# A change to a kernel

A Trainium2 kernel in raw Bass. Each change is traced through the code before it is run; then its result is given, and at the end why.

## The inputs

From the reference program:

~~~python
kernel_name = 'mk_gnn_ffn_d1_gnn_r32_4f9da9'
~~~

The reference program's inputs, by name, type and shape:

~~~text
x: float32 [3125, 256]
src: int32 [53125]
dst: int32 [53125]
L0_gnn_W_self: float32 [256, 256]
L0_gnn_W_neigh: float32 [256, 256]
L0_gnn_b: float32 [256]
L0_ffn_gate_w: float32 [256, 16]
L0_ffn_gate_b: float32 [16]
L0_ffn_w1: float32 [16, 256, 512]
L0_ffn_b1: float32 [16, 512]
L0_ffn_w2: float32 [16, 512, 256]
L0_ffn_b2: float32 [16, 256]
L0_ffn_gamma: float32 [256]
L0_ffn_beta: float32 [256]
~~~

## The kernel

This version passes the check below. Parts that the changes do not touch are left out, as marked.

~~~python
import concourse.bass as bass
from concourse import mybir
from contextlib import ExitStack
N = 3125
D = 256
E = 53125
NEXP = 16
F = 512
EPS = 1e-5
P = 128
KC = D // P
FC = F // P
BT = 125
NB = N // BT
GB = 5
NG = NB // GB
GT = GB * BT
ET = -(-E // P)
TPR = 8
ER = ET // TPR
ETP = ET + 8
QT = 4
QR = 4
RING = QT * QR
NIT = ET // RING
LAG = 2
AGGW = N + P + 9
FAR = 1.0e6
NWIN = -(-N // P)
WSS = 16.0
WS1 = 16.0
WS2 = 64.0
NITEM = NEXP + (2 * N - NEXP) // P
SKIP = 1 << 20
ARENA = 7680
NTHR = -(-N // P)
FETCH_AHEAD = 6
def build(nc, x, src, dst, w_self, w_neigh, gnn_b, gate_w, gate_b, w1, b1, w2, b2, gamma, beta, out):
    f32, f16, i32, u32 = mybir.dt.float32, mybir.dt.float16, mybir.dt.int32, mybir.dt.uint32
    ALU = mybir.AluOpType
    ACT = mybir.ActivationFunctionType
    AX = mybir.AxisListType
    ctx = ExitStack()
    with ctx:
        def sb(name, shape, dt=f32):
            return ctx.enter_context(nc.sbuf_tensor(name, shape, dt))
        def sem(name):
            return ctx.enter_context(nc.semaphore(name))
        def dram(name, shape, dt=f32):
            return nc.dram_tensor(name, shape, dt, kind="Internal").ap()
        h_tab = dram("h_tab", [N, 2 * D], f16)
# ... lines 52 to 56 left out
        AGG = sb("AGG", [P, KC + 1, AGGW])
        ident = sb("ident", [P, P])
        ident16 = sb("ident16", [P, P], f16)
        iota = sb("iota", [P, P])
        iotap = sb("iotap", [P, 1])
# ... lines 62 to 66 left out
        ws = sb("ws", [P, 2, KC, D], f16)
        wn = sb("wn", [P, KC, D])
        gw = sb("gw", [P, KC, NEXP])
        brow = sb("brow", [1, D])
        gb_b = sb("gb_b", [BT, NEXP])
        beta_b = sb("beta_b", [BT, D])
        b1T = sb("b1T", [P, NEXP * FC])
        need = sb("need", [1, ER + 1])
# ... lines 75 to 82 left out
        irregular = sb("irregular", [1, 1], i32)
        arena = sb("arena", [P, ARENA])
        at = [0]
        def part(words):
            a = at[0]
            at[0] += words
            assert at[0] <= ARENA, at[0]
            return arena[:, a:a + words]
        pro = W2[:, :, :, :, :].rearrange("p e s c f -> p (e s c f)").bitcast(f32)
        X = pro[0:BT, 0:NB * D].rearrange("p (b d) -> p b d", d=D)
        H = pro[0:BT, NB * D:2 * NB * D].rearrange("p (b d) -> p b d", d=D)
        pr1 = W1[:, :, :, :, :].rearrange("p e s c f -> p (e s c f)").bitcast(f32)
        H16 = pr1[0:BT, 0:NB * D].bitcast(f16).rearrange("p (b a d) -> p b a d", a=2, d=D)
        o = NB * D
        L = TPR * P
        srow = pr1[0:ER, o:o + L].bitcast(i32)
        drow = pr1[0:ER, o + L:o + 2 * L].bitcast(i32)
        drow2 = pr1[0:ER, o + 2 * L:o + 3 * L].bitcast(i32)
        srowf = pr1[0:ER, o + 3 * L:o + 4 * L]
        drowf = pr1[0:ER, o + 4 * L:o + 5 * L]
        drowf2 = pr1[0:ER, o + 5 * L:o + 6 * L]
        o += 6 * L
        wsf = pr1[:, o:o + KC * D].rearrange("p (k d) -> p k d", d=D)
        b1rows = pr1[0:NEXP * FC, o + KC * D:o + KC * D + P]
        o += KC * D + P
        stats0 = pr1[0:BT, o:o + NB * 6].rearrange("p (b s) -> p b s", s=6)
        mv0 = pr1[0:BT, o + 200:o + 200 + NB * 2].rearrange("p (b s) -> p b s", s=2)
        rstd0 = pr1[0:BT, o + 260:o + 260 + NB]
        tmp0 = [pr1[0:BT, a:a + NB] for a in (o + 290, o + 320)]
        bmin = pr1[0:ER, o + 350:o + 351]
        bmax = pr1[0:ER, o + 351:o + 352]
        bad = pr1[0:ER, o + 352:o + 353]
        badf = pr1[0:1, o + 353:o + 354]
        lateness = pr1[0:1, o + 354:o + 355]
        late_row = pr1[0:1, o + 360:o + 360 + ER]
        wnf = pr1[:, o + 420:o + 420 + KC * D].rearrange("p (k d) -> p k d", d=D)
        assert o + 420 + KC * D <= NEXP * 2 * KC * F // 2
        msg = part(RING * D).bitcast(f16).rearrange("p (q u a d) -> p q u a d", u=QT, a=2, d=D)
        oh = part(2 * QT * P // 2).bitcast(f16).rearrange("p (h u c) -> p h u c", u=QT, c=P)
        wstg1 = W1[:, NEXP - 1, :, :, :].rearrange("p s c f -> p (s c f)").bitcast(f32)
        wstg2 = W2[:, NEXP - 1, :, :, :].rearrange("p s c f -> p (s c f)").bitcast(f32)
        srcT = part(ET).bitcast(i32)
        relT = part(ETP)
        base_row = part(ER).bitcast(i32)
# ... lines 127 to 139 left out
        BK = NB * 2
        CH = BK // NG
# ... lines 142 to 145 left out
        AFTER_GT = N + 1
        ag = [AFTER_GT]
        def spare(words):
            a = ag[0]
            ag[0] += words
            assert ag[0] <= (KC + 1) * AGGW, ag[0]
            return agg_f[:, a:a + words]
# ... lines 153 to 181 left out
        WPLACE = 2 * KC * F + 4 * FC * D
# ... lines 183 to 195 left out
        Z = [z.rearrange("p (b k d) -> p b k d", k=2, d=D) for z in late[0:NG]]
        late = late[NG:]
        Y = [late[c // 2][:, c % 2 * GB * D:(c % 2 + 1) * GB * D].rearrange("p (b d) -> p b d", d=D) for c in range(NG)]
# ... lines 199 to 207 left out
        PS = ctx.enter_context(nc.psum_tensor("PS", [P, 8, 512], f32))
# ... lines 209 to 221 left out
        p_sum = [PS[0:BT, 3 * s:3 * s + 3, :].rearrange("p n (h d) -> p (n h) d", d=D) for s in range(2)]
        const_loaded = sem("const_loaded")
        consts_made = sem("consts_made")
        edges_loaded = sem("edges_loaded")
        edge_pads = sem("edge_pads")
        x_loaded = [sem(f"x_loaded{c}") for c in range(NG)]
        h_made = sem("h_made")
        h_hi = sem("h_hi")
        h_lo = sem("h_lo")
        h_lo_dve = sem("h_lo_dve")
        flag_ready = sem("flag_ready")
        fb_staged = sem("fb_staged")
        fb_gathered = [sem(f"fb_gathered{u}") for u in range(TPR)]
# ... lines 235 to 238 left out
        h_stored = sem("h_stored")
        dve_step = sem("dve_step")
        waits_passed = sem("waits_passed")
        rows_ready = sem("rows_ready")
        edge_T = sem("edge_T")
        edge_out = sem("edge_out")
# ... lines 245 to 315 left out
        out_last = sem("out_last")
        out_stored = sem("out_stored")
        out_b = out.rearrange("(c b p) d -> c p b d", p=BT, b=GB)
        POOL_LOW = 3
        BANKED = [slice(b, min(b + 2, GB)) for b in range(0, GB, 2)]
        x_b = x.rearrange("(c b p) d -> c p b d", p=BT, b=GB)
        h_b = h_tab.rearrange("(c b p) d -> c p b d", p=BT, b=GB)
        DMA = 16
        def carry(engine):
            engine.sem_inc(waits_passed, 1)
        def counted_link(engine, signal, base):
            n = [0]
            def link(ins, alone=False):
                n[0] += 1
                ins.then_inc(signal, 1)
                engine.wait_ge(signal, base + n[0])
                if alone:
                    carry(engine)
            return link, n
        def rsqrt(v, link, var, tmp, y):
            link(v.tensor_scalar(tmp[0], var, EPS, None, ALU.add))
            link(v.tensor_scalar(tmp[1].bitcast(i32), tmp[0].bitcast(i32), 1, None, ALU.logical_shift_right))
            link(v.tensor_scalar(y.bitcast(i32), tmp[1].bitcast(i32), -1.0, float(0x5F3759DF), ALU.mult, ALU.add))
            for _ in range(3):
                link(v.scalar_tensor_tensor(tmp[1], y, -0.5, y, ALU.mult, ALU.mult))
                link(v.tensor_tensor(tmp[1], tmp[1], tmp[0], ALU.mult))
                link(v.scalar_tensor_tensor(y, tmp[1], 1.5, y, ALU.add, ALU.mult))
        def run_item(job, n, ahead, m):
            k = n + ahead
            if m is not None:
                job(k % 4, m + k // 4)
            elif 0 <= k < NITEM:
                job(k % 4, k // 4)
        block = ctx.enter_context(nc.Block())
        SPANS = [(0, LAG, "both", None), (LAG, LAG + 1, "both", "first"), (LAG + 1, NEXP - 1, "both", "block"),
                 (NEXP - 1, NEXP, "last w1", "block"), (NEXP, NIT - 1, None, "block"), (NIT - 1, NIT, None, "last")]
        LATE = [(1, LAG + 1, "both", False, False), (LAG + 1, LAG + 2, "both", True, False),
                (LAG + 2, NEXP, "both", True, True), (NEXP, NEXP + 1, "last w1", True, True), (NEXP + 1, NIT, None, True, True)]
        @block.sync
        def _(sp):
            full = ER - 1
            rest = E - full * L
            sp.wait_ge(edge_pads, 3)
            for t, a in ((srow, src), (drow, dst), (drow2, dst)):
                sp.dma_start(t[0:full, :], a[0:full * L].rearrange("(r c) -> r c", c=L)).then_inc(edges_loaded, DMA)
                sp.dma_start(t[full:ER, 0:rest], a[full * L:E].rearrange("(r c) -> r c", r=1)).then_inc(edges_loaded, DMA)
            for c in range(NG):
                sp.dma_start(X[:, c * GB:(c + 1) * GB, :], x_b[c]).then_inc(x_loaded[c], DMA)
            for t, a in ((wsf, w_self.rearrange("(k p) d -> p k d", p=P)),
                         (wnf, w_neigh.rearrange("(k p) d -> p k d", p=P)),
                         (gw[:, :, :], gate_w.rearrange("(k p) e -> p k e", p=P)),
                         (brow[:, :], gnn_b.rearrange("(a d) -> a d", a=1)),
                         (gb_b[:, :], gate_b.rearrange("(a d) -> a d", a=1).to_broadcast([BT, NEXP])),
                         (beta_b[:, :], beta.rearrange("(a d) -> a d", a=1).to_broadcast([BT, D])),
                         (b1rows, b1.rearrange("e (c f) -> (e c) f", f=P))):
                sp.dma_start(t, a).then_inc(const_loaded, DMA)
            for c in range(NG):
                if c < POOL_LOW:
                    sp.wait_ge(h_lo, c + 1)
                else:
                    sp.wait_ge(h_lo_dve, c - POOL_LOW + 1)
                sp.dma_start(h_b[c], H16[:, c * GB:(c + 1) * GB, :, :].rearrange("p b a d -> p b (a d)")).then_inc(h_stored, DMA)
            sp.wait_ge(h_stored, NG * DMA)
            sp.wait_ge(edge_out, 6)
            sp.sem_inc(w1_lo, 1)
            sp.sem_inc(w2_lo, 1)
            sp.sem_inc(hT_made, 1)
# ... lines 383 to 385 left out
            def block_load(j):
                sp.wait_ge(hT_made, j + 1)
                sp.dma_start(hx_h[0:BT, :, :], h_tab[bass.ds(j * BT, BT), :].rearrange("p (a d) -> p a d", a=2)).then_inc(hxh_loaded, DMA)
                sp.wait_ge(x1_made, j + 1)
                sp.dma_start(hx_x[0:BT, :], x[bass.ds(j * BT, BT), :]).then_inc(hxx_loaded, DMA)
            def block_store(j):
                sp.wait_ge(x1_ready, j + 1)
                sp.dma_start(xx_tab[bass.ds(j * BT, BT), :].rearrange("p (a d) -> p a d", a=2), xx[0:BT, :, :]).then_inc(xx_stored, DMA)
                sp.wait_ge(xt_lo, j + 1)
                carry(sp)
                sp.dma_start(xh_tab[bass.ds(j * BT, BT), :].rearrange("p (a d) -> p a d", a=2), xh[0:BT, :, :]).then_inc(xh_stored, DMA)
# ... lines 397 to 421 left out
            def xx_load(q):
                sp.dma_start(XX3[q][0:BT, :, :, :],
                             xx_tab[q * GT:(q + 1) * GT, :].rearrange("(b p) (a d) -> p b a d", p=BT, a=2)).then_inc(zx_loaded[q], DMA)
# ... lines 425 to 446 left out
        def _(pool):
            g = nc.gpsimd
            g.iota(iota[:, :], [[1, P]], base=0, channel_multiplier=0, allow_small_or_imprecise_dtypes=True).then_inc(consts_made, 1)
            g.iota(iotap[:, :], [[0, 1]], base=0, channel_multiplier=1, allow_small_or_imprecise_dtypes=True).then_inc(consts_made, 1)
            g.iota(need[0:1, 1:ER + 1], [[BT, NIT], [0, 2]], base=-BT * (LAG - 1), channel_multiplier=0,
                   allow_small_or_imprecise_dtypes=True).then_inc(consts_made, 1)
            g.memset(ident[:, :], 0.0).then_inc(consts_made, 1)
            g.memset(lower[:, :], 0.0).then_inc(consts_made, 1)
            g.memset(bias_one[:, :], WSS).then_inc(consts_made, 1)
            g.memset(ones16[:, :], 1.0).then_inc(consts_made, 1)
            pool.wait_ge(consts_made, 3)
            g.memset(need[0:1, 0:1], 0.0).then_inc(consts_made, 1)
            pool.wait_ge(consts_made, 8)
            g.affine_select(out=ident[:, :], in_=ident[:, :], compare_op=ALU.not_equal, fill=1.0,
                            base=0, pattern=[[-1, P]], channel_multiplier=1).then_inc(consts_made, 1)
            g.affine_select(out=lower[:, :], in_=lower[:, :], compare_op=ALU.is_ge, fill=1.0,
                            base=0, pattern=[[-1, BT]], channel_multiplier=1).then_inc(consts_made, 1)
            g.tensor_copy(iota16[:, :], iota[:, :]).then_inc(consts_made, 1)
            pool.wait_ge(consts_made, 11)
            g.tensor_copy(ident16[:, :], ident[:, :]).then_inc(consts_made, 1)
            g.tensor_copy(lower16[:, :], lower[:, :]).then_inc(consts_made, 1)
            pool.wait_ge(edges_loaded, 6 * DMA)
            g.tensor_copy(srowf, srow).then_inc(rows_ready, 1)
            g.memset(AGG[:, :, :], 0.0).then_inc(consts_made, 1)
            for c in range(POOL_LOW):
                bs = slice(c * GB, (c + 1) * GB)
                pool.wait_ge(h_hi, c + 1)
                g.tensor_tensor(H16[:, bs, 1, :], H[:, bs, :], H16[:, bs, 0, :], ALU.subtract).then_inc(h_lo, 1)
            pool.wait_ge(h_stored, NG * DMA)
            pool.wait_ge(flag_ready, 1)
            flag = pool.value_load(irregular[0:1, 0:1], min_val=0, max_val=1)
            with pool.If(flag == 1):
                with pool.Fori(0, NWIN) as w:
                    with pool.Fori(0, ER) as r:
                        pool.wait_ge(fb_staged, ER * w + r + 1)
                        carry(pool)
                        for j in range(TPR):
# ... lines 484 to 486 left out
            for q in range(NIT * QR):
                s = q % QR
                if q >= QR:
                    pool.wait_ge(quads_done, q + 1)
                for u in range(QT):
                    t = QT * q + u
# ... lines 493 to 510 left out
            def fetch(n):
                pool.wait_ge(x16_copied, n + 1)
                g.indirect_dma_start(xsr[:, n % 4, :].bitcast(f16), None, xh_tab[:, :],
                                     bass.IndirectOffsetOnAxis(ap=tok_of[:, n:n + 1], axis=0)).then_inc(xs_in[n % 4], DMA)
            def send(n):
                pool.wait_ge(yo_ready, n + 3)
                g.indirect_dma_start(z_tab[:, :], bass.IndirectOffsetOnAxis(ap=meta_of[:, n, 0:1].bitcast(i32), axis=0),
                                     yo[:, n % 4, :], None, bounds_check=2 * N - 1, oob_is_err=False).then_inc(yo_out[n % 4], DMA)
# ... lines 519 to 526 left out
            def add_x1(q):
                pool.wait_ge(scaled, q + 1)
                g.tensor_tensor(Y[q][0:BT, :, :], Y[q][0:BT, :, :], XX3[q][0:BT, :, 0, :], ALU.add).then_inc(out_ready, 1)
            def add_z(q):
                pool.wait_ge(zx_loaded[q], 2 * DMA)
                for bs in BANKED:
                    g.tensor_tensor(Z[q][0:BT, bs, 0, :], Z[q][0:BT, bs, 0, :], Z[q][0:BT, bs, 1, :], ALU.add).then_inc(z_added, 1)
            for q in range(NG - 1):
                add_z(q)
# ... lines 536 to 539 left out
        @block.scalar
        def _(act):
            a = nc.scalar
            act.wait_ge(edge_T, 1)
            a.activation(srcT[:, 0:ET].rearrange("p (r j) -> p j r", j=TPR), PS[:, 0:TPR, 0:ER], ACT.Copy).then_inc(edge_out, 1)
            a.activation(relT[:, 0:ET].rearrange("p (r j) -> p j r", j=TPR), PS[:, 0:TPR, P:P + ER], ACT.Copy).then_inc(edge_out, 1)
            a.activation(base_row[0:1, :], PS[0:1, 0, 2 * P:2 * P + ER], ACT.Copy).then_inc(edge_out, 1)
            a.activation(b1T[:, :], PS[:, 2, 2 * P:2 * P + NEXP * FC], ACT.Copy).then_inc(edge_out, 1)
            for c in range(NG):
                bs = slice(c * GB, (c + 1) * GB)
                act.wait_ge(h_made, c + 1)
                a.activation(H16[:, bs, 0, :], H[:, bs, :], ACT.Copy).then_inc(h_hi, 1)
            act.wait_ge(edge_out, 6)
            act.wait_ge(h_stored, NG * DMA)
            act.wait_ge(flag_ready, 1)
            flag = act.value_load(irregular[0:1, 0:1], min_val=0, max_val=1)
            with act.If(flag == 1):
                with act.Fori(0, NWIN) as w:
                    with act.Fori(0, ER) as r:
                        act.wait_ge(fb_done, ER * w + r + 1)
                        a.activation(stage[:, 0:2, :], srcT[:, bass.ds(TPR * r, TPR)].rearrange("p (h u) -> p h u", u=QT),
                                     ACT.Copy).then_inc(fb_staged, 1)
                act.wait_ge(fb_done, ER * NWIN + 1)
            def hT_out(j):
                act.wait_ge(hT_made, j + 2)
                a.activation(hT, p_hT[:, :, :, 0:BT], ACT.Copy).then_inc(hT_copied, 1)
            def xt_high(j):
                act.wait_ge(xt_made, j + 1)
                act.wait_ge(xh_stored, DMA * (j + 1))
                a.activation(xh[0:BT, 0, :], xx[0:BT, 1, :], ACT.Copy).then_inc(xt_hi, 1)
            def xtT_out(j):
                act.wait_ge(xtT_made, j + 1)
                a.activation(xtT, p_xT[:, :, 0:BT], ACT.Copy).then_inc(xtT_copied, 1)
            for lo, hi, weights, first, second in LATE:
                with act.Fori(lo, hi) as i:
# ... lines 575 to 605 left out
            def x_out(s, m):
                n = 4 * m + s
                act.wait_ge(x16_made, n + 1)
                act.wait_ge(l1_done, n + 1)
                a.activation(xT[:, s % 2, :, :, :], p_x16[s % 2], ACT.Copy).then_inc(x16_copied, 1)
            def relu(s, m):
                n = 4 * m + s
                act.wait_ge(l1_done, n + 3)
                act.wait_ge(w1_copied, n + 1)
                act.wait_ge(h_split, n + 1)
                for c in range(FC):
                    ins = a.activation(hr[:, s % 2, c * P:(c + 1) * P], p_h[s % 2][:, c * P:(c + 1) * P], ACT.Relu,
                                       bias=b1e[:, s % 2, c:c + 1], scale=1.0 / WS1)
                ins.then_inc(relu_done, 1)
            def high(s, m):
                n = 4 * m + s
                act.wait_ge(relu_done, n + 3)
                act.wait_ge(l2_done, n + 1)
                a.activation(hh[:, s % 2, :], hr[:, s % 2, :], ACT.Copy).then_inc(hi_split, 1)
            def weigh(s, m):
                n = 4 * m + s
                act.wait_ge(l2_done, n + 3)
                if m > 0:
                    act.wait_ge(yo_out[s], DMA * m)
                a.activation(yo[:, s, :], p_y[s % 2], ACT.Copy, scale=meta_of[:, n, 1:2]).then_inc(yo_ready, 1)
            act.wait_ge(items_ready, 1)
            act.sem_inc(relu_done, 2)
            act.sem_inc(yo_ready, 2)
            act.sem_inc(x16_copied, 4)
            def act_step(n, m=None):
                for job, ahead in ((x_out, 3), (relu, 2), (high, 2), (weigh, 0)):
                    run_item(job, n, ahead, m)
# ... lines 638 to 646 left out
        @block.tensor
        def _(pe):
            t = nc.tensor
            pe.wait_ge(consts_made, 14)
            pe.wait_ge(rows_ready, 3)
            for j in range(TPR):
                t.transpose(PS[:, j, 0:ER], srowf[:, j * P:(j + 1) * P], ident[0:ER, 0:ER])
                t.transpose(PS[:, j, P:P + ER], drowf[:, j * P:(j + 1) * P], ident[0:ER, 0:ER])
            t.transpose(PS[0:1, 0, 2 * P:2 * P + ER], bmin, ident[0:ER, 0:ER])
            t.transpose(PS[0:1, 1, 2 * P:2 * P + ER], bad, ident[0:ER, 0:ER])
            pe.wait_ge(const_loaded, 7 * DMA)
            ins = t.transpose(PS[:, 2, 2 * P:2 * P + NEXP * FC], b1rows, ident[0:NEXP * FC, 0:NEXP * FC])
            ins.then_inc(edge_T, 1)
            pe.wait_ge(edge_out, 6)
            pe.sem_inc(quads_done, QR)
            def tile_sums(bank, s, u, h, first, last):
                p = p_agg[bank]
                for k in range(KC):
                    for a in range(2):
                        t.matmul(p[:, k, :], msg[:, s, u, a, k * P:(k + 1) * P], oh[:, h, u, :],
                                 start=(first and a == 0), stop=(last and a == 1))
                return t.matmul(p[:, KC, :], ones16[:, :], oh[:, h, u, :], start=first, stop=last)
            pe.wait_ge(flag_ready, 1)
            flag = pe.value_load(irregular[0:1, 0:1], min_val=0, max_val=1)
            with pe.If(flag == 1):
# ... lines 672 to 679 left out
            def turn_h(j):
                pe.wait_ge(hxh_loaded, DMA * (j + 1))
                for a in range(2):
                    for k in range(KC):
                        ins = t.transpose(p_hT[:, a, k, 0:BT], hx_h[0:BT, a, k * P:(k + 1) * P], ident16[0:BT, 0:BT])
                ins.then_inc(hT_made, 1)
            def x1_sum(j):
                pe.wait_ge(hT_copied, j + 1)
                pe.wait_ge(x1_made, j + 1)
                t.matmul(p_x1, bias_one[:, :], brow[:, :], start=True, stop=False)
                for ha, wa in ((0, 0), (1, 0), (0, 1)):
                    for k in range(KC):
                        t.matmul(p_x1, hT[:, ha, k, :], ws[:, wa, k, :], start=False, stop=False)
                pe.wait_ge(mean_made, j + 1)
                for k in range(KC):
                    ins = t.matmul(p_x1, meanT[:, k, :], wn[:, k, :], start=False, stop=(k == KC - 1))
                ins.then_inc(x1_summed, 1)
            def turn_xt(j):
                pe.wait_ge(xt_made, j + 1)
                for k in range(KC):
                    ins = t.transpose(p_xT[:, k, 0:BT], xx[0:BT, 1, k * P:(k + 1) * P], ident[0:BT, 0:BT])
                ins.then_inc(xtT_made, 1)
            def gate(j):
                pe.wait_ge(xtT_copied, j + 1)
                for k in range(KC):
                    ins = t.matmul(p_lg, xtT[:, k, :], gw[:, k, :], start=(k == 0), stop=(k == KC - 1))
                ins.then_inc(logits, 1)
# ... lines 707 to 749 left out
            def turn(s, m):
                n = 4 * m + s
                pe.wait_ge(xs_in[s], DMA * (m + 1))
                pe.wait_ge(x16_copied, n + 3)
                v = xsr[:, s, :].bitcast(f16).rearrange("p (a k h) -> p a k h", a=2, k=KC)
                for h in range(2):
                    for k in range(KC):
                        ins = t.transpose(p_x16[s % 2][:, h, k, :], v[:, h, k, :], ident16[:, :])
                ins.then_inc(x16_made, 1)
            def up(s, m):
                n = 4 * m + s
                pe.wait_ge(w1_copied, n + 1)
                pe.wait_ge(x16_copied, n + 5)
                pe.wait_ge(relu_done, n + 1)
                for c in range(FC):
                    terms = [(wa, xa, k) for wa, xa in ((0, 0), (0, 1), (1, 0)) for k in range(KC)]
                    for y, (wa, xa, k) in enumerate(terms):
                        ins = t.matmul(p_h[s % 2][:, c * P:(c + 1) * P], w1e[:, s % 2, wa, k, c * P:(c + 1) * P],
                                       xT[:, s % 2, xa, k, :], start=(y == 0), stop=(y == len(terms) - 1))
                ins.then_inc(l1_done, 1)
            def down(s, m):
                n = 4 * m + s
                pe.wait_ge(w2_copied, n + 1)
                pe.wait_ge(h_split, n + 3)
                pe.wait_ge(yo_ready, n + 1)
                terms = [(h, wa, c) for h, wa in ((hh, 0), (hh, 1), (hl, 0)) for c in range(FC)]
                for y, (h, wa, c) in enumerate(terms):
                    ins = t.matmul(p_y[s % 2], h[:, s % 2, c * P:(c + 1) * P], w2e[:, s, wa, c, :],
                                   start=(y == 0), stop=(y == len(terms) - 1))
                ins.then_inc(l2_done, 1)
# ... lines 780 to 784 left out
            def pe_step(n, m=None):
                for job, ahead in ((turn, 3), (up, 2), (down, 0)):
                    run_item(job, n, ahead, m)
# ... lines 788 to 796 left out
            for q in range(NG):
# ... lines 798 to 801 left out
                for b in range(GB):
                    pe.wait_ge(z_added, len(BANKED) * q + b // 2 + 1)
                    t.matmul(p_sum[s][:, b, :], ident[0:BT, 0:BT], XX3[q][0:BT, b, 1, :], start=True, stop=False)
                    t.matmul(p_sum[s][:, b, :], ident[0:BT, 0:BT], Z[q][0:BT, b, 0, :], start=False, stop=False)
# ... lines 806 to 808 left out
        @block.vector
        def _(dve):
            v = nc.vector
            v.memset(srow, 0).then_inc(edge_pads, 1)
            v.memset(drow, int(FAR)).then_inc(edge_pads, 1)
            v.memset(drow2, 0).then_inc(edge_pads, 1)
            link, n0 = counted_link(dve, dve_step, 0)
            dve.wait_ge(edges_loaded, 6 * DMA)
            v.tensor_copy(drowf, drow)
            link(v.tensor_copy(drowf2, drow2))
            link(v.tensor_reduce(bmin, drowf, AX.X, ALU.min))
            link(v.tensor_reduce(bmax, drowf2, AX.X, ALU.max))
            v.tensor_scalar(drowf, drowf, bmin, None, ALU.subtract).then_inc(rows_ready, 1)
            link(v.tensor_scalar(bmax, bmax, bmin, None, ALU.subtract))
            v.tensor_scalar(bad, bmax, float(P) - 0.5, None, ALU.is_gt).then_inc(rows_ready, 1)
            v.memset(relT[:, ET:ETP], FAR)
            for c in range(NG):
                dve.wait_ge(x_loaded[c], DMA)
                bs = range(c * GB, (c + 1) * GB)
                for b in bs:
                    ins = v.bn_stats(stats0[:, b, :], X[:, b, :])
                link(ins)
                for b in bs:
                    ins = v.bn_aggr(mv0[:, b, :], stats0[:, b, :])
            link(ins)
            rsqrt(v, link, mv0[:, :, 1], tmp0, rstd0)
            for c in range(NG):
                for b in range(c * GB, (c + 1) * GB):
                    ins = v.tensor_scalar(H[:, b, :], X[:, b, :], mv0[:, b, 0:1], rstd0[:, b:b + 1], ALU.subtract, ALU.mult)
                ins.then_inc(h_made, 1)
            for c in range(POOL_LOW, NG):
                bs = slice(c * GB, (c + 1) * GB)
                dve.wait_ge(h_made, c + 1)
                dve.wait_ge(h_hi, c + 1)
                v.tensor_tensor(H16[:, bs, 1, :], H[:, bs, :], H16[:, bs, 0, :], ALU.subtract).then_inc(h_lo_dve, 1)
            dve.wait_ge(const_loaded, 7 * DMA)
            v.tensor_scalar(wn[:, :, :], wnf, WSS, None, ALU.mult).then_inc(edge_out, 1)
            link(v.tensor_scalar(ws[:, 0, :, :], wsf, WSS, None, ALU.mult))
            v.scalar_tensor_tensor(ws[:, 1, :, :], wsf, WSS, ws[:, 0, :, :], ALU.mult, ALU.subtract).then_inc(edge_out, 1)
            dve.wait_ge(edge_out, 6)
            dve.wait_ge(consts_made, 14)
            v.tensor_reduce(badf, PS[0:1, 1, 2 * P:2 * P + ER], AX.X, ALU.max)
            link(v.tensor_tensor(late_row, need[:, 0:ER], PS[0:1, 0, 2 * P:2 * P + ER], ALU.subtract))
            link(v.tensor_reduce(lateness, late_row, AX.X, ALU.max))
            link(v.tensor_scalar(lateness, lateness, 0.5, None, ALU.is_gt))
            link(v.tensor_tensor(badf, badf, lateness, ALU.max))
            v.tensor_copy(irregular[:, :], badf).then_inc(flag_ready, 1)
            dve.wait_ge(flag_ready, 1)
            def onehots(r, h, signal):
                v.tensor_tensor(oh[:, h, :, :], iota16[:, :].unsqueeze(1).to_broadcast([P, QT, P]),
                                relT[:, bass.ds(TPR * r + QT * h, QT)].unsqueeze(2).to_broadcast([P, QT, P]),
                                ALU.is_equal).then_inc(signal, 1)
            flag = dve.value_load(irregular[0:1, 0:1], min_val=0, max_val=1)
            with dve.If(flag == 1):
                dve.sem_inc(fb_done, 1)
                dve.sem_inc(fb_moved, 1)
                with dve.Fori(0, NWIN) as w:
                    with dve.Fori(0, ER) as r:
# ... lines 867 to 873 left out
                        win = AGG[:, :, bass.ds(base, P)]
                        v.tensor_tensor(win, win, p_agg[0], ALU.add).then_inc(fb_done, 1)
                    dve.wait_ge(fb_done, ER * w + ER + 1)
                    v.tensor_scalar(relT[:, 0:ET], relT[:, 0:ET], -float(P), None, ALU.add).then_inc(fb_moved, 1)
# ... lines 878 to 881 left out
            def quad_onehots(r, h, ahead):
                if ahead is not None:
                    dve.wait_ge(quads_done, ahead + 1 + QR)
                onehots(r, h, oh_ready)
            def add(i, g):
                r = 2 * i + g
                base = dve.value_load(base_row[0:1, bass.ds(r, 1)], min_val=0, max_val=N)
                dve.wait_ge(quads_done, 2 * r + 2 + QR)
                dve.wait_ge(adds_done, r + 2)
                win = AGG[:, :, bass.ds(base, P)]
                v.tensor_tensor(win, win, p_agg[g], ALU.add).then_inc(adds_done, 1)
# ... lines 893 to 895 left out
            def mean(j):
                link, _ = counted_link(dve, deg_step, 2 * j)
                link(v.tensor_scalar_max(deg, AGG[:, KC, bass.ds(j * BT, BT)], 1.0), alone=True)
                link(v.reciprocal(deg, deg))
                v.tensor_tensor(meanT, AGG[:, 0:KC, bass.ds(j * BT, BT)], deg.unsqueeze(1).to_broadcast([P, KC, BT]),
                                ALU.mult).then_inc(mean_made, 1)
            LN_STEPS = 15
# ... lines 903 to 918 left out
            def xt_low(j):
                dve.wait_ge(xt_hi, j + 1)
                v.tensor_tensor(xh[0:BT, 1, :], xx[0:BT, 1, :], xh[0:BT, 0, :], ALU.subtract).then_inc(xt_lo, 1)
# ... lines 922 to 1039 left out
            def load_w(s, m):
                n = 4 * m + s
                e = dve.value_load(items[0:1, bass.ds(n, 1)], min_val=0, max_val=NEXP - 1)
                dve.wait_ge(l1_done, n + 1)
                dve.wait_ge(relu_done, n + 1)
                v.tensor_copy(b1e[:, s % 2, :], b1T[:, bass.ds(e * FC, FC)])
                v.tensor_copy(w1e[:, s % 2, :, :, :].rearrange("p a k f -> p (a k f)"),
                              W1[:, bass.ds(e, 1), :, :, :].rearrange("p e a k f -> p (e a k f)")).then_inc(w1_copied, 1)
                if not (isinstance(m, int) and m == 0):
                    dve.wait_ge(l2_done, 4 * (m - 1) + s + 3)
                v.tensor_copy(w2e[:, s, :, :, :].rearrange("p a c d -> p (a c d)"),
                              W2[:, bass.ds(e, 1), :, :, :].rearrange("p e a c d -> p (e a c d)")).then_inc(w2_copied, 1)
            def split(s, m):
                n = 4 * m + s
                dve.wait_ge(hi_split, n + 1)
                v.tensor_tensor(hl[:, s % 2, :], hr[:, s % 2, :], hh[:, s % 2, :], ALU.subtract).then_inc(h_split, 1)
# ... lines 1056 to 1058 left out
            def dve_step_of(n, m=None):
                for job, ahead in ((load_w, 3), (split, 2)):
                    run_item(job, n, ahead, m)
# ... lines 1062 to 1089 left out
_INS = ["x", "src", "dst", "L0_gnn_W_self", "L0_gnn_W_neigh", "L0_gnn_b", "L0_ffn_gate_w", "L0_ffn_gate_b",
        "L0_ffn_w1", "L0_ffn_b1", "L0_ffn_w2", "L0_ffn_b2", "L0_ffn_gamma", "L0_ffn_beta"]
def kernel(**inputs):
# ... lines 1093 to 1098 left out
    for name in _INS:
        a = np.ascontiguousarray(inputs[name])
        arrays[f"in_{name}"] = a
        args.append(nc.dram_tensor(f"in_{name}", a.shape, mb.dt.from_np(a.dtype), kind="ExternalInput").ap())
    args.append(nc.dram_tensor("out_0", (N, D), mb.dt.float32, kind="ExternalOutput").ap())
# ... lines 1104 to 1107 left out
~~~

## The check

Each version is built for the chip and then run in the instruction-level simulator with its race detector on. The run must end, and the outputs must be finite and agree with the reference within bounds. A version can fail by a data race, a semaphore race, a deadlock, NaN or inf, wrong values, a read of memory that it has not written, or a refusal by the build. The simulator fills memory that was never written with NaN and refuses most reads of bytes that still belong to an earlier tile.

## Change 1, to the kernel above

~~~diff
--- before.py
+++ after.py
@@ -35,6 +35,13 @@
 ARENA = 7680
 NTHR = -(-N // P)
 FETCH_AHEAD = 6
+PSPLIT = 112
+PRO = [4, 6, 6, 6, 3]
+PRO_AT = [sum(PRO[:c]) for c in range(len(PRO) + 1)]
+NPRO = len(PRO)
+LASTROW = E - (ER - 1) * TPR * P
+PADS = TPR * P - LASTROW
+RSTEPS = 13
 def build(nc, x, src, dst, w_self, w_neigh, gnn_b, gate_w, gate_b, w1, b1, w2, b2, gamma, beta, out):
     f32, f16, i32, u32 = mybir.dt.float32, mybir.dt.float16, mybir.dt.int32, mybir.dt.uint32
     ALU = mybir.AluOpType
@@ -97,10 +104,8 @@
         L = TPR * P
         srow = pr1[0:ER, o:o + L].bitcast(i32)
         drow = pr1[0:ER, o + L:o + 2 * L].bitcast(i32)
-        drow2 = pr1[0:ER, o + 2 * L:o + 3 * L].bitcast(i32)
         srowf = pr1[0:ER, o + 3 * L:o + 4 * L]
         drowf = pr1[0:ER, o + 4 * L:o + 5 * L]
-        drowf2 = pr1[0:ER, o + 5 * L:o + 6 * L]
         o += 6 * L
         wsf = pr1[:, o:o + KC * D].rearrange("p (k d) -> p k d", d=D)
         b1rows = pr1[0:NEXP * FC, o + KC * D:o + KC * D + P]
@@ -108,6 +113,7 @@
         stats0 = pr1[0:BT, o:o + NB * 6].rearrange("p (b s) -> p b s", s=6)
         mv0 = pr1[0:BT, o + 200:o + 200 + NB * 2].rearrange("p (b s) -> p b s", s=2)
         rstd0 = pr1[0:BT, o + 260:o + 260 + NB]
+        nmr0 = pr1[0:BT, o + 960:o + 960 + NB]
         tmp0 = [pr1[0:BT, a:a + NB] for a in (o + 290, o + 320)]
         bmin = pr1[0:ER, o + 350:o + 351]
         bmax = pr1[0:ER, o + 351:o + 352]
@@ -115,8 +121,9 @@
         badf = pr1[0:1, o + 353:o + 354]
         lateness = pr1[0:1, o + 354:o + 355]
         late_row = pr1[0:1, o + 360:o + 360 + ER]
+        pad_far = pr1[:, o + 356:o + 357]
         wnf = pr1[:, o + 420:o + 420 + KC * D].rearrange("p (k d) -> p k d", d=D)
-        assert o + 420 + KC * D <= NEXP * 2 * KC * F // 2
+        assert o + 1000 <= NEXP * 2 * KC * F // 2
         msg = part(RING * D).bitcast(f16).rearrange("p (q u a d) -> p q u a d", u=QT, a=2, d=D)
         oh = part(2 * QT * P // 2).bitcast(f16).rearrange("p (h u c) -> p h u c", u=QT, c=P)
         wstg1 = W1[:, NEXP - 1, :, :, :].rearrange("p s c f -> p (s c f)").bitcast(f32)
@@ -222,13 +229,18 @@
         p_sum = [PS[0:BT, 3 * s:3 * s + 3, :].rearrange("p n (h d) -> p (n h) d", d=D) for s in range(2)]
         const_loaded = sem("const_loaded")
         consts_made = sem("consts_made")
-        edges_loaded = sem("edges_loaded")
-        edge_pads = sem("edge_pads")
-        x_loaded = [sem(f"x_loaded{c}") for c in range(NG)]
+        src_loaded = sem("src_loaded")
+        dst_loaded = sem("dst_loaded")
+        agg_zeroed = sem("agg_zeroed")
+        rel_padded = sem("rel_padded")
+        const_out = sem("const_out")
+        b1_T = sem("b1_T")
+        x_loaded = [sem(f"x_loaded{c}") for c in range(NPRO)]
+        x_stats = sem("x_stats")
+        rsqrt_steps = sem("rsqrt_steps")
         h_made = sem("h_made")
         h_hi = sem("h_hi")
         h_lo = sem("h_lo")
-        h_lo_dve = sem("h_lo_dve")
         flag_ready = sem("flag_ready")
         fb_staged = sem("fb_staged")
         fb_gathered = [sem(f"fb_gathered{u}") for u in range(TPR)]
@@ -316,10 +328,10 @@
         out_last = sem("out_last")
         out_stored = sem("out_stored")
         out_b = out.rearrange("(c b p) d -> c p b d", p=BT, b=GB)
-        POOL_LOW = 3
+        HALVES = [slice(0, PSPLIT), slice(PSPLIT, BT)]
         BANKED = [slice(b, min(b + 2, GB)) for b in range(0, GB, 2)]
-        x_b = x.rearrange("(c b p) d -> c p b d", p=BT, b=GB)
-        h_b = h_tab.rearrange("(c b p) d -> c p b d", p=BT, b=GB)
+        x_b = x.rearrange("(p b) d -> p b d", b=NB)
+        h_b = h_tab.rearrange("(p b) d -> p b d", b=NB)
         DMA = 16
         def carry(engine):
             engine.sem_inc(waits_passed, 1)
@@ -353,30 +365,17 @@
                 (LAG + 2, NEXP, "both", True, True), (NEXP, NEXP + 1, "last w1", True, True), (NEXP + 1, NIT, None, True, True)]
         @block.sync
         def _(sp):
-            full = ER - 1
-            rest = E - full * L
-            sp.wait_ge(edge_pads, 3)
-            for t, a in ((srow, src), (drow, dst), (drow2, dst)):
-                sp.dma_start(t[0:full, :], a[0:full * L].rearrange("(r c) -> r c", c=L)).then_inc(edges_loaded, DMA)
-                sp.dma_start(t[full:ER, 0:rest], a[full * L:E].rearrange("(r c) -> r c", r=1)).then_inc(edges_loaded, DMA)
-            for c in range(NG):
-                sp.dma_start(X[:, c * GB:(c + 1) * GB, :], x_b[c]).then_inc(x_loaded[c], DMA)
-            for t, a in ((wsf, w_self.rearrange("(k p) d -> p k d", p=P)),
-                         (wnf, w_neigh.rearrange("(k p) d -> p k d", p=P)),
-                         (gw[:, :, :], gate_w.rearrange("(k p) e -> p k e", p=P)),
-                         (brow[:, :], gnn_b.rearrange("(a d) -> a d", a=1)),
-                         (gb_b[:, :], gate_b.rearrange("(a d) -> a d", a=1).to_broadcast([BT, NEXP])),
-                         (beta_b[:, :], beta.rearrange("(a d) -> a d", a=1).to_broadcast([BT, D])),
-                         (b1rows, b1.rearrange("e (c f) -> (e c) f", f=P))):
-                sp.dma_start(t, a).then_inc(const_loaded, DMA)
-            for c in range(NG):
-                if c < POOL_LOW:
-                    sp.wait_ge(h_lo, c + 1)
-                else:
-                    sp.wait_ge(h_lo_dve, c - POOL_LOW + 1)
-                sp.dma_start(h_b[c], H16[:, c * GB:(c + 1) * GB, :, :].rearrange("p b a d -> p b (a d)")).then_inc(h_stored, DMA)
-            sp.wait_ge(h_stored, NG * DMA)
-            sp.wait_ge(edge_out, 6)
+            for c in range(NPRO):
+                bs = slice(PRO_AT[c], PRO_AT[c + 1])
+                for ps in HALVES:
+                    sp.dma_start(X[ps, bs, :], x_b[ps, bs, :]).then_inc(x_loaded[c], DMA)
+            for c in range(NPRO):
+                bs = slice(PRO_AT[c], PRO_AT[c + 1])
+                sp.wait_ge(h_lo, c + 1)
+                for ps in HALVES:
+                    sp.dma_start(h_b[ps, bs, :], H16[ps, bs, :, :].rearrange("p b a d -> p b (a d)")).then_inc(h_stored, DMA)
+            sp.wait_ge(h_stored, 2 * NPRO * DMA)
+            sp.wait_ge(const_out, 3)
             sp.sem_inc(w1_lo, 1)
             sp.sem_inc(w2_lo, 1)
             sp.sem_inc(hT_made, 1)
@@ -465,14 +464,12 @@
             pool.wait_ge(consts_made, 11)
             g.tensor_copy(ident16[:, :], ident[:, :]).then_inc(consts_made, 1)
             g.tensor_copy(lower16[:, :], lower[:, :]).then_inc(consts_made, 1)
-            pool.wait_ge(edges_loaded, 6 * DMA)
+            pool.wait_ge(src_loaded, 4 * DMA)
             g.tensor_copy(srowf, srow).then_inc(rows_ready, 1)
-            g.memset(AGG[:, :, :], 0.0).then_inc(consts_made, 1)
-            for c in range(POOL_LOW):
-                bs = slice(c * GB, (c + 1) * GB)
-                pool.wait_ge(h_hi, c + 1)
-                g.tensor_tensor(H16[:, bs, 1, :], H[:, bs, :], H16[:, bs, 0, :], ALU.subtract).then_inc(h_lo, 1)
-            pool.wait_ge(h_stored, NG * DMA)
+            for k in range(KC + 1):
+                g.memset(AGG[:, k, :], 0.0).then_inc(agg_zeroed, 1)
+            pool.wait_ge(h_stored, 2 * NPRO * DMA)
+            pool.wait_ge(edge_out, 3)
             pool.wait_ge(flag_ready, 1)
             flag = pool.value_load(irregular[0:1, 0:1], min_val=0, max_val=1)
             with pool.If(flag == 1):
@@ -540,17 +537,38 @@
         @block.scalar
         def _(act):
             a = nc.scalar
-            act.wait_ge(edge_T, 1)
-            a.activation(srcT[:, 0:ET].rearrange("p (r j) -> p j r", j=TPR), PS[:, 0:TPR, 0:ER], ACT.Copy).then_inc(edge_out, 1)
-            a.activation(relT[:, 0:ET].rearrange("p (r j) -> p j r", j=TPR), PS[:, 0:TPR, P:P + ER], ACT.Copy).then_inc(edge_out, 1)
-            a.activation(base_row[0:1, :], PS[0:1, 0, 2 * P:2 * P + ER], ACT.Copy).then_inc(edge_out, 1)
-            a.activation(b1T[:, :], PS[:, 2, 2 * P:2 * P + NEXP * FC], ACT.Copy).then_inc(edge_out, 1)
-            for c in range(NG):
-                bs = slice(c * GB, (c + 1) * GB)
+            full = ER - 1
+            wide = full // DMA * DMA
+            for t, e, signal in ((drow, dst, dst_loaded), (srow, src, src_loaded)):
+                act.dma_start(t[0:wide, :], e[0:wide * L].rearrange("(r c) -> r c", c=L)).then_inc(signal, DMA)
+                act.dma_start(t[wide:full, :], e[wide * L:full * L].rearrange("(r c) -> r c", c=L)).then_inc(signal, DMA)
+                act.dma_start(t[full:ER, 0:LASTROW], e[full * L:E].rearrange("(r c) -> r c", r=1)).then_inc(signal, DMA)
+                act.dma_start(t[full:ER, LASTROW:L], e[E - PADS:E].rearrange("(r c) -> r c", r=1)).then_inc(signal, DMA)
+            for t, e in ((wsf, w_self.rearrange("(k p) d -> p k d", p=P)),
+                         (wnf, w_neigh.rearrange("(k p) d -> p k d", p=P)),
+                         (gw[:, :, :], gate_w.rearrange("(k p) e -> p k e", p=P)),
+                         (brow[:, :], gnn_b.rearrange("(a d) -> a d", a=1)),
+                         (gb_b[:, :], gate_b.rearrange("(a d) -> a d", a=1).to_broadcast([BT, NEXP])),
+                         (beta_b[:, :], beta.rearrange("(a d) -> a d", a=1).to_broadcast([BT, D])),
+                         (b1rows, b1.rearrange("e (c f) -> (e c) f", f=P))):
+                act.dma_start(t, e).then_inc(const_loaded, DMA)
+            for c in range(NPRO):
+                bs = slice(PRO_AT[c], PRO_AT[c + 1])
+                act.wait_ge(x_stats, c + 1)
+                for b in range(PRO_AT[c], PRO_AT[c + 1]):
+                    ins = a.activation(H[:, b, :], X[:, b, :], ACT.Identity, bias=nmr0[:, b:b + 1], scale=rstd0[:, b:b + 1])
+                ins.then_inc(h_made, 1)
                 act.wait_ge(h_made, c + 1)
                 a.activation(H16[:, bs, 0, :], H[:, bs, :], ACT.Copy).then_inc(h_hi, 1)
-            act.wait_ge(edge_out, 6)
-            act.wait_ge(h_stored, NG * DMA)
+                if c == 0:
+                    act.wait_ge(edge_T, 1)
+                    a.activation(srcT[:, 0:ET].rearrange("p (r j) -> p j r", j=TPR), PS[:, 0:TPR, 0:ER], ACT.Copy).then_inc(edge_out, 1)
+                    a.activation(relT[:, 0:ET].rearrange("p (r j) -> p j r", j=TPR), PS[:, 0:TPR, P:P + ER], ACT.Copy).then_inc(edge_out, 1)
+                    a.activation(base_row[0:1, :], PS[0:1, 0, 2 * P:2 * P + ER], ACT.Copy).then_inc(edge_out, 1)
+            act.wait_ge(b1_T, 1)
+            a.activation(b1T[:, :], PS[:, 2, 2 * P:2 * P + NEXP * FC], ACT.Copy).then_inc(const_out, 1)
+            act.wait_ge(const_out, 3)
+            act.wait_ge(h_stored, 2 * NPRO * DMA)
             act.wait_ge(flag_ready, 1)
             flag = act.value_load(irregular[0:1, 0:1], min_val=0, max_val=1)
             with act.If(flag == 1):
@@ -647,17 +665,18 @@
         @block.tensor
         def _(pe):
             t = nc.tensor
-            pe.wait_ge(consts_made, 14)
+            pe.wait_ge(consts_made, 13)
             pe.wait_ge(rows_ready, 3)
             for j in range(TPR):
                 t.transpose(PS[:, j, 0:ER], srowf[:, j * P:(j + 1) * P], ident[0:ER, 0:ER])
                 t.transpose(PS[:, j, P:P + ER], drowf[:, j * P:(j + 1) * P], ident[0:ER, 0:ER])
             t.transpose(PS[0:1, 0, 2 * P:2 * P + ER], bmin, ident[0:ER, 0:ER])
-            t.transpose(PS[0:1, 1, 2 * P:2 * P + ER], bad, ident[0:ER, 0:ER])
+            ins = t.transpose(PS[0:1, 1, 2 * P:2 * P + ER], bad, ident[0:ER, 0:ER])
+            ins.then_inc(edge_T, 1)
             pe.wait_ge(const_loaded, 7 * DMA)
-            ins = t.transpose(PS[:, 2, 2 * P:2 * P + NEXP * FC], b1rows, ident[0:NEXP * FC, 0:NEXP * FC])
-            ins.then_inc(edge_T, 1)
-            pe.wait_ge(edge_out, 6)
+            pe.wait_ge(edge_out, 3)
+            t.transpose(PS[:, 2, 2 * P:2 * P + NEXP * FC], b1rows, ident[0:NEXP * FC, 0:NEXP * FC]).then_inc(b1_T, 1)
+            pe.wait_ge(const_out, 3)
             pe.sem_inc(quads_done, QR)
             def tile_sums(bank, s, u, h, first, last):
                 p = p_agg[bank]
@@ -809,50 +828,80 @@
         @block.vector
         def _(dve):
             v = nc.vector
-            v.memset(srow, 0).then_inc(edge_pads, 1)
-            v.memset(drow, int(FAR)).then_inc(edge_pads, 1)
-            v.memset(drow2, 0).then_inc(edge_pads, 1)
             link, n0 = counted_link(dve, dve_step, 0)
-            dve.wait_ge(edges_loaded, 6 * DMA)
-            v.tensor_copy(drowf, drow)
-            link(v.tensor_copy(drowf2, drow2))
-            link(v.tensor_reduce(bmin, drowf, AX.X, ALU.min))
-            link(v.tensor_reduce(bmax, drowf2, AX.X, ALU.max))
-            v.tensor_scalar(drowf, drowf, bmin, None, ALU.subtract).then_inc(rows_ready, 1)
+            dve.wait_ge(dst_loaded, 4 * DMA)
+            link(v.tensor_reduce(bmin, drow, AX.X, ALU.min))
+            v.tensor_scalar(drowf, drow, bmin, None, ALU.subtract).then_inc(rows_ready, 1)
+            link(v.tensor_reduce(bmax, drow, AX.X, ALU.max))
             link(v.tensor_scalar(bmax, bmax, bmin, None, ALU.subtract))
             v.tensor_scalar(bad, bmax, float(P) - 0.5, None, ALU.is_gt).then_inc(rows_ready, 1)
             v.memset(relT[:, ET:ETP], FAR)
-            for c in range(NG):
-                dve.wait_ge(x_loaded[c], DMA)
-                bs = range(c * GB, (c + 1) * GB)
-                for b in bs:
-                    ins = v.bn_stats(stats0[:, b, :], X[:, b, :])
-                link(ins)
-                for b in bs:
-                    ins = v.bn_aggr(mv0[:, b, :], stats0[:, b, :])
-            link(ins)
-            rsqrt(v, link, mv0[:, :, 1], tmp0, rstd0)
-            for c in range(NG):
-                for b in range(c * GB, (c + 1) * GB):
-                    ins = v.tensor_scalar(H[:, b, :], X[:, b, :], mv0[:, b, 0:1], rstd0[:, b:b + 1], ALU.subtract, ALU.mult)
-                ins.then_inc(h_made, 1)
-            for c in range(POOL_LOW, NG):
-                bs = slice(c * GB, (c + 1) * GB)
-                dve.wait_ge(h_made, c + 1)
+            def low(c):
+                bs = slice(PRO_AT[c], PRO_AT[c + 1])
                 dve.wait_ge(h_hi, c + 1)
-                v.tensor_tensor(H16[:, bs, 1, :], H[:, bs, :], H16[:, bs, 0, :], ALU.subtract).then_inc(h_lo_dve, 1)
+                v.tensor_tensor(H16[:, bs, 1, :], H[:, bs, :], H16[:, bs, 0, :], ALU.subtract).then_inc(h_lo, 1)
+            def edge_flags():
+                dve.wait_ge(consts_made, 13)
+                dve.wait_ge(edge_out, 3)
+                v.tensor_reduce(badf, PS[0:1, 1, 2 * P:2 * P + ER], AX.X, ALU.max)
+                v.tensor_scalar(pad_far, iotap[:, :], LASTROW % P - 0.5, FAR, ALU.is_gt, ALU.mult)
+                link(v.tensor_tensor(late_row, need[:, 0:ER], PS[0:1, 0, 2 * P:2 * P + ER], ALU.subtract))
+                link(v.tensor_reduce(lateness, late_row, AX.X, ALU.max))
+                v.tensor_tensor(relT[:, ET - 1:ET], relT[:, ET - 1:ET], pad_far, ALU.add).then_inc(rel_padded, 1)
+                link(v.tensor_scalar(lateness, lateness, 0.5, None, ALU.is_gt))
+                link(v.tensor_tensor(badf, badf, lateness, ALU.max))
+                v.tensor_copy(irregular[:, :], badf).then_inc(flag_ready, 1)
+            def rsqrt_step(c, k):
+                bs = slice(PRO_AT[c], PRO_AT[c + 1])
+                y, t0, t1 = rstd0[:, bs], tmp0[0][:, bs], tmp0[1][:, bs]
+                if k > 0:
+                    dve.wait_ge(rsqrt_steps, (RSTEPS - 1) * c + k)
+                if k == 0:
+                    ins = v.tensor_scalar(t0, mv0[:, bs, 1], EPS, None, ALU.add)
+                elif k == 1:
+                    ins = v.tensor_scalar(t1.bitcast(i32), t0.bitcast(i32), 1, None, ALU.logical_shift_right)
+                elif k == 2:
+                    ins = v.tensor_scalar(y.bitcast(i32), t1.bitcast(i32), -1.0, float(0x5F3759DF), ALU.mult, ALU.add)
+                elif k == RSTEPS - 1:
+                    v.scalar_tensor_tensor(nmr0[:, bs], mv0[:, bs, 0], -1.0, y, ALU.mult, ALU.mult).then_inc(x_stats, 1)
+                    return
+                elif k % 3 == 0:
+                    ins = v.scalar_tensor_tensor(t1, y, -0.5, y, ALU.mult, ALU.mult)
+                elif k % 3 == 1:
+                    ins = v.tensor_tensor(t1, t1, t0, ALU.mult)
+                else:
+                    ins = v.scalar_tensor_tensor(y, t1, 1.5, y, ALU.add, ALU.mult)
+                ins.then_inc(rsqrt_steps, 1)
+            for c in range(NPRO + 1):
+                k = RSTEPS if c == 0 else 0
+                if c < NPRO:
+                    dve.wait_ge(x_loaded[c], 2 * DMA)
+                    for b in range(PRO_AT[c], PRO_AT[c + 1]):
+                        ins = v.bn_stats(stats0[:, b, :], X[:, b, :])
+                        for _ in range(3 if k < RSTEPS else 0):
+                            if k < RSTEPS:
+                                rsqrt_step(c - 1, k)
+                                k += 1
+                while k < RSTEPS:
+                    rsqrt_step(c - 1, k)
+                    k += 1
+                if c < NPRO:
+                    link(ins)
+                    for b in range(PRO_AT[c], PRO_AT[c + 1]):
+                        ins = v.bn_aggr(mv0[:, b, :], stats0[:, b, :])
+                    link(ins)
+                if c >= 2:
+                    low(c - 2)
+                if c == 2:
+                    edge_flags()
+            low(NPRO - 1)
             dve.wait_ge(const_loaded, 7 * DMA)
-            v.tensor_scalar(wn[:, :, :], wnf, WSS, None, ALU.mult).then_inc(edge_out, 1)
+            v.tensor_scalar(wn[:, :, :], wnf, WSS, None, ALU.mult).then_inc(const_out, 1)
             link(v.tensor_scalar(ws[:, 0, :, :], wsf, WSS, None, ALU.mult))
-            v.scalar_tensor_tensor(ws[:, 1, :, :], wsf, WSS, ws[:, 0, :, :], ALU.mult, ALU.subtract).then_inc(edge_out, 1)
-            dve.wait_ge(edge_out, 6)
-            dve.wait_ge(consts_made, 14)
-            v.tensor_reduce(badf, PS[0:1, 1, 2 * P:2 * P + ER], AX.X, ALU.max)
-            link(v.tensor_tensor(late_row, need[:, 0:ER], PS[0:1, 0, 2 * P:2 * P + ER], ALU.subtract))
-            link(v.tensor_reduce(lateness, late_row, AX.X, ALU.max))
-            link(v.tensor_scalar(lateness, lateness, 0.5, None, ALU.is_gt))
-            link(v.tensor_tensor(badf, badf, lateness, ALU.max))
-            v.tensor_copy(irregular[:, :], badf).then_inc(flag_ready, 1)
+            v.scalar_tensor_tensor(ws[:, 1, :, :], wsf, WSS, ws[:, 0, :, :], ALU.mult, ALU.subtract).then_inc(const_out, 1)
+            dve.wait_ge(const_out, 3)
+            dve.wait_ge(rel_padded, 1)
+            dve.wait_ge(agg_zeroed, KC + 1)
             dve.wait_ge(flag_ready, 1)
             def onehots(r, h, signal):
                 v.tensor_tensor(oh[:, h, :, :], iota16[:, :].unsqueeze(1).to_broadcast([P, QT, P]),
~~~

### Trace

1. The hunks in order.
 - Constants: `PSPLIT`, `PRO`, `PRO_AT`, `NPRO`, `LASTROW`, `PADS`, `RSTEPS`.
 - Scratch in `pr1`: `drow2` and `drowf2` go; `nmr0` and `pad_far` are added.
 - Semaphores: three names go (`edges_loaded`, `edge_pads`, `h_lo_dve`), eight arrive, and `x_loaded` keeps five entries.
 - Views `x_b` and `h_b`: from blocks of 125 rows to 25 consecutive rows per partition.
 - SP: only x loads and `h_tab` stores remain, each in two partition halves.
 - Pool: waits `src_loaded`, zeroes `AGG` in three memsets on `agg_zeroed`, no longer computes low halves, waits `edge_out` 3.
 - ACT: issues edge and constant DMAs, normalises X into H, evacuates edge transposes after chunk 0 and `b1T` last.
 - PE: `consts_made` 13; the b1 transpose moves behind `edge_out` 3 and signals `b1_T`.
 - DVE: int32 reductions, interleaved statistics and rsqrt, all low halves, edge flags, pad repair.

2. Constants. E = 53125 gives ET = 416, ER = 52, L = 1024. `LASTROW` = 53125 − 51·1024 = 901, `PADS` = 123. `PRO` sums to 25 = NB, with `PRO_AT` 0, 4, 10, 16, 22, 25. NPRO is 5.

3. Scratch addresses. After the offsets are advanced, o = 6400 + 6144 + 512 + 128 = 13184. `tmp0` uses o+290..314 and o+320..344, `bmin` to `lateness` o+350..354, `pad_far` o+356, `late_row` o+360..411, `wnf` o+420..931, `nmr0` o+960..984. None overlap. The bound o+1000 = 14184 is below 16384, and `wstg1` begins at 15·1024 = 15360. Early weight staging therefore misses all of it.

4. Are all edge bytes written? Rows 0..47, 48..50, row 51 columns 0..900, and row 51 columns 901..1023 come from four DMAs per array. The last copies `e[E - PADS:E]`, 123 words, exactly filling the row. Each semaphore reaches 64, and both waits are `4 * DMA`, the full total; the Trainium skill's DMA page warns against intermediate values. The removed memsets are therefore not needed for initialisation.

5. Do repeated edges corrupt a sum? The pads duplicate real dst values of row 51, so `bmin` and `bmax` are unchanged. Pad tile column is 8·51+7 = 415 = ET−1, where valid partitions are 0..4 (901 mod 128 = 5). `pad_far` is FAR where `iotap` > 4.5, hence partitions 5..127, 123 of them. The add puts those relT entries near 1e6, so no one-hot matches, and their src indices are valid rows. In the fallback, subtracting 128 for 25 windows leaves them far. Counts agree.

6. Is the relT add ordered? ACT writes `relT[:, 0:ET]` and `base_row`; `dve.wait_ge(edge_out, 3)` demands all three ACT increments. `pad_far` is written before two linked instructions whose waits precede the add. DVE is FIFO, and a link on a later instruction was already the form covering an earlier one. `rel_padded` is awaited before `onehots`. Closed.

7. Int32 operands: `tensor_reduce(bmin, drow, ...)` and `tensor_scalar(drowf, drow, bmin, ...)` have an fp32 output and an fp32 pointer scalar. VectorE converts integers to fp32, exact below 2^24; dst is at most 3124. Inputs share start partition 0. Closed.

8. rsqrt steps. k = 0..11 increment `rsqrt_steps`, 12 per chunk; each step k > 0 waits 12c+k, the number already issued. For chunk 0, k=1 waits 1 and k=12 waits 12; for chunk 4, k=12 waits 60. k = 3..11 are three Newton rounds. k = 12 makes −mean·y and increments `x_stats`. Only DVE increments it, so no other increment meets those waits.

9. The DVE outer loop. c=0 does four `bn_stats` with k=13, so no steps. c=1 has six, three steps after each, finishing 13 at the fifth. c=4 has three, giving nine steps, then the while loop does four. c=5 skips loading and runs 13 steps for chunk 4. `link(ins)` then attaches to the last `bn_stats` even when rsqrt instructions follow; the wait comes after them and the increment still fires on that earlier instruction. Statistics slices are disjoint from those in the running rsqrt. `low` runs for 0..3 at c=2..5 and then 4.

10. Could the order deadlock? DVE at c=2 waits `h_hi` 1, from ACT chunk 0, which needs only `x_stats` 1 from c=1. `edge_flags` waits `edge_out` 3: ACT chunk 0 then `edge_T` 1, from PE after `rows_ready` 3 (two from DVE before the loop, one from Pool after src loads) and `consts_made` 13. Pool's increments are 7, 8, 11, 13. PE next waits constants and `edge_out` 3, then gives `b1_T`; ACT gives one `const_out`, DVE two after `low(4)`, which needs ACT chunk 4 and `x_stats` 5. No cycle. Any use of the old counts in the omitted lines cannot be seen.

11. PSUM. ACT reads banks 0..7 after `edge_T`; PE's late write to bank 2 waits for `edge_out` 3. DVE reads banks 0 and 1 after the same wait, so bank 2 does not clash. Aggregation matmuls come after `flag_ready`, which follows DVE's PSUM reads. `b1T` is read after `b1_T`, and PE resumes after `const_out` 3. Closed.

12. H path. ACT computes x·rstd + nmr with [125,1] fp32 pointers, legal for ACTIVATE, equal to the old formula within fp32 rounding. It waits on `h_made` before copying the high half; DVE waits `h_hi`, SP waits `h_lo`. Loads wait both halves, `2 * DMA`. Stores total 2·5·16 = 160, which SP, Pool and ACT await. Both views map node 25p+b, so `h_tab` stays in node order for the later readers.

13. Reuse of W1 and W2 areas. ACT passes `const_out` 3, 160 stores and `flag_ready`, covering X, H, H16, `wnf`, `wsf` and flag scratch. Pool adds `edge_out` 3 before its gathers on `srcT`. `AGG` is zeroed on three `agg_zeroed` increments, which DVE awaits before its first window add. Semaphores grow by five; the total cannot be formed.

14. No fault follows from the printed lines. The riskiest new access is the read-modify-write of `relT[:, ET - 1:ET]`, closed by `dve.wait_ge(edge_out, 3)` before it and `dve.wait_ge(rel_padded, 1)` after it. The remaining doubt is the omitted lines and the late `then_inc` on `bn_stats`. The forecast is a pass.

Verdict before the run: it passes the check (chance of passing: 84 in 100).

### Result

The version passed the check.

## Why change 1 passed

A near version failed with a data race:

~~~text
PsumBankConflict: PSUM bank conflict (core 0): Activation READ(PS) and the earlier PE WRITE(PS) both use PSUM bank 2, partitions 0-31, and nothing orders them: the earlier instruction is PE instruction #19 and engine Activation is only synchronized with PE instructions through #18.
Prior Instruction I-3613 :  PE Matmult wait:S[const_loaded]>=112 out=[dt.float32@PS_set+1280:[[4096, 128], [1, 64]]] in=[dt.float32@ident_set:[[128, 64], [1, 64]], dt.float32@W1_set+13056:[[16384, 64], [1, 128]]] start_tensor_calc=True stop_tensor_calc=True is_transpose=True tile_size=(64, 128) tile_position=(0, 0)  update:S[b1_T]++1
[cut]
~~~

From that version to this one:

~~~diff
--- before.py
+++ after.py
@@ -675,6 +675,6 @@
             ins.then_inc(edge_T, 1)
             pe.wait_ge(const_loaded, 7 * DMA)
+            pe.wait_ge(edge_out, 3)
             t.transpose(PS[:, 2, 2 * P:2 * P + NEXP * FC], b1rows, ident[0:NEXP * FC, 0:NEXP * FC]).then_inc(b1_T, 1)
-            pe.wait_ge(edge_out, 3)
             pe.wait_ge(const_out, 3)
             pe.sem_inc(quads_done, QR)
~~~

The tightest place is PSUM bank 2. ACT's `srcT` and `relT` copies read `PS[:, 0:TPR, ...]`, all eight banks, after `edge_T` 1. PE then writes the b1 transpose into bank 2, at columns 256 to 319: different columns, same bank. The Trainium skill's PSUM page gives the rule: two engines must not access one bank × 32-partition quadrant at once, disjoint columns included.

In the passing order, `pe.wait_ge(edge_out, 3)` stands before that transpose. Only ACT's three evacuations increment `edge_out`, so all three reads have finished before PE writes. ACT's own `b1T` read waits for `b1_T`.

The near version differs only in issuing the transpose before that wait. Its message names the pair: an Activation read of PS against PE instruction #19, which updates `b1_T`, on bank 2, partitions 0-31, with ACT synchronized only through #18. Eight pairs of transposes plus the `bmin` and `bad` ones make 18, the last carrying `edge_T`. Which ACT copy was caught is not printed in full; likely one of the two that read bank 2, since the `base_row` copy reads only bank 0.

DVE's flag reads of banks 0 and 1 wait on the same three increments.

On a chip. No chip run of this version is shown, and a pass in the simulator leaves that open.

The trace in hindsight. The forecast was right. Step 11 decided it: "PE's late write to bank 2 waits for `edge_out` 3", exactly the line whose place separates this version from the near one. The closing step instead ranked the `relT[:, ET - 1:ET]` update as riskiest; its ordering holds too. Recounted: 901 and 123 for the last row, 64 per edge array, 13 `consts_made`, 60 as the last `rsqrt_steps` wait, 160 for the stores, five more semaphores. The pass settles, for the simulator and on the paths that this run executed, the open doubts about the omitted lines, the semaphore total and the `then_inc` placed on a `bn_stats` after later instructions were issued. Step 10 and the last step left users of old counts in omitted lines open.

To carry over. When one PE transpose is split off from a group under its own semaphore, check every other engine's read of the PSUM bank × 32-partition quadrants it writes, whatever the columns, and see that each is ordered against the write: for example by that read's completion count before the write, or by the write's own semaphore before the read, as with ACT's `b1T` read.
